# A change to a kernel

A Trainium2 kernel in raw Bass. Each change is traced through the code before it is run; then its result is given, and at the end why.

## The inputs

From the reference program:

~~~python
kernel_name = 'mk_conv_preact_d4_conv_nhwc96_e064d3'
~~~

The reference program's inputs, by name, type and shape:

~~~text
x: float32 [8, 64, 64, 96]
L0_conv_in_proj_w: float32 [384, 96]
L0_conv_conv_w: float32 [192, 1, 3, 3]
L0_conv_conv_b: float32 [192]
L0_conv_x_proj_w: float32 [4, 48, 192]
L0_conv_dt_proj_w: float32 [4, 192, 16]
L0_conv_dt_proj_b: float32 [4, 192]
L0_conv_A_logs: float32 [768, 16]
L0_conv_Ds: float32 [768]
L0_conv_ln_gamma: float32 [192]
L0_conv_ln_beta: float32 [192]
L0_conv_out_proj_w: float32 [96, 192]
L1_conv_in_proj_w: float32 [384, 96]
L1_conv_conv_w: float32 [192, 1, 3, 3]
L1_conv_conv_b: float32 [192]
L1_conv_x_proj_weight: float32 [4, 38, 192]
L1_conv_dt_projs_weight: float32 [4, 192, 6]
L1_conv_dt_projs_bias: float32 [4, 192]
L1_conv_A_logs: float32 [768, 16]
L1_conv_Ds: float32 [768]
L1_conv_out_norm_w: float32 [192]
L1_conv_out_norm_b: float32 [192]
L1_conv_out_proj_w: float32 [96, 192]
L2_conv_in_proj_w: float32 [384, 96]
L2_conv_conv_w: float32 [192, 1, 3, 3]
L2_conv_conv_b: float32 [192]
L2_conv_x_proj_w: float32 [4, 38, 192]
L2_conv_dt_projs_w: float32 [4, 192, 6]
L2_conv_dt_projs_b: float32 [4, 192]
L2_conv_A_logs: float32 [4, 192, 16]
L2_conv_Ds: float32 [4, 192]
L2_conv_ln_g: float32 [192]
L2_conv_ln_b: float32 [192]
L2_conv_out_proj_w: float32 [96, 192]
L3_conv_W_in: float32 [384, 96]
L3_conv_conv_w: float32 [192, 3]
L3_conv_conv_b: float32 [192]
L3_conv_W_x: float32 [38, 192]
L3_conv_W_dt: float32 [192, 6]
L3_conv_b_dt: float32 [192]
L3_conv_A_log: float32 [192, 16]
L3_conv_D: float32 [192]
L3_conv_W_out: float32 [96, 192]
~~~

## The kernel

This version passes the check below. Parts that the changes do not touch are left out, as marked.

~~~python
from contextlib import ExitStack
import numpy as np
import concourse.bass as bass
from concourse import mybir
F32 = mybir.dt.float32
BF16 = mybir.dt.bfloat16
ALU = mybir.AluOpType
ACT = mybir.ActivationFunctionType
P = 128
NBATCH, SIDE, DM = 8, 64, 96
L = SIDE * SIDE
DI = 2 * DM
NS = 16
RMAX = 16
PAIRS = NBATCH // 2
TILES = 3
BANK = 512
BANKS_L = L // BANK
ROWS_PER_BANK = BANK // SIDE
CH = 1024
HALVES = CH // BANK
NCH = L // CH
PAD = SIDE + 2
GN_EPS = LN_EPS = 1e-5
KINDS = ["cross", "snake", "cross", "causal"]
# ... lines 26 to 33 stand in the diff
    if kind != "snake":
        return [(slice(0, SIDE), natural[:, a:b, :])]
    lo, hi = SIDE - 1 - a, SIDE - 1 - b
    flipped = natural[:, lo:(hi if hi >= 0 else None):-1, 1::2]
    return [(slice(0, None, 2), natural[:, a:b, 0::2]), (slice(1, None, 2), flipped)]
def column_order(kind, image):
    if kind != "snake":
        return [(slice(0, SIDE), image.rearrange("p h w -> p w h"))]
    return [(slice(0, None, 2), image[:, 0::2, :].rearrange("p h w -> p w h")),
            (slice(1, None, 2), image[:, 1::2, ::-1].rearrange("p h w -> p w h"))]
def stage_semaphores(nc, ctx, names):
    return {n: ctx.enter_context(nc.semaphore(n)) for n in names.split()}
def clear(nc, sem):
    for s in sem.values():
        nc.sync.sem_clear(s)
    nc.all_engine_barrier()
def to_channels_stage(nc, T, x_in, x_t):
    names = ("tokens_in transposed copied tokens_used stored")
    blocks = L // P
    with ExitStack() as ctx:
        sem = stage_semaphores(nc, ctx, names)
        tokens = ctx.enter_context(nc.sbuf_tensor("tokens", [P, blocks, DM], F32))
        chan = ctx.enter_context(nc.sbuf_tensor("chan", [DM, L], F32))
        ps = ctx.enter_context(nc.psum_tensor("ps_t", [P, 2, BANK], F32))
        with nc.Block() as block:
            @block.sync
            def _(sp):
                with sp.Fori(0, NBATCH) as b:
# ... lines 62 to 67 left out
            def _(pe):
                pe.sem_inc(sem["tokens_used"], 1)
                with pe.Fori(0, NBATCH) as b:
                    pe.wait_ge(sem["tokens_in"], b * 16 + 16)
                    for c in range(BANKS_L):
                        pe.wait_ge(sem["copied"], b * BANKS_L + (c + 1))
                        for j in range(4):
                            mm = pe.transpose(ps[0:DM, c % 2, j * P:(j + 1) * P], tokens[:, 4 * c + j, :],
                                              T["ident"][:, :])
                            if j == 3:
                                mm.then_inc(sem["transposed"], 1)
                    pe.wait_ge(sem["transposed"], b * BANKS_L + BANKS_L)
                    pe.sem_inc(sem["tokens_used"], 1)
            @block.scalar
            def _(act):
                act.sem_inc(sem["copied"], 2)
                act.sem_inc(sem["stored"], 16)
# ... lines 85 to 91 left out
def setup_stage(nc, T, W, layers, neg_a):
    names = ("logs_in exp_done neg_done stored")
    with ExitStack() as ctx:
        sem = stage_semaphores(nc, ctx, names)
        cols = [DIRS[KINDS[n]] * TILES * NS for n in layers]
        logs = [ctx.enter_context(nc.sbuf_tensor(f"logs{n}", [P, c], F32)) for n, c in zip(layers, cols)]
        with nc.Block() as block:
            @block.sync
            def _(sp):
# ... lines 101 to 108 left out
            def _(act):
# ... lines 110 to 113 left out
            def _(dve):
# ... lines 115 to 118 left out
def expand_stage(nc, kind, T, W, x_t, useq, zgate):
    K = DIRS[kind]
# ... lines 121 to 127 left out
    with ExitStack() as ctx:
        sem = stage_semaphores(nc, ctx, names)
        def sb(name, shape, dt=F32):
            return ctx.enter_context(nc.sbuf_tensor(name + W["tag"], shape, dt))
# ... lines 132 to 142 left out
        ps = ctx.enter_context(nc.psum_tensor("ps_e" + W["tag"], [P, 4, BANK], F32))
# ... lines 144 to 151 left out
        with nc.Block() as block:
            @block.sync
            def _(sp):
# ... lines 155 to 178 left out
            def _(pe):
                pe.wait_ge(sem["w_in"], 48)
                with pe.Fori(0, PAIRS) as p:
# ... lines 182 to 189 left out
                    for t in range(TILES):
                        for which in range(2):
                            for c in range(BANKS_L):
                                cols = slice(c * BANK, (c + 1) * BANK)
                                pe.wait_ge(sem["ps_free"], p * PER + (m + 1))
                                o = which * DI
                                if t != 1:
                                    mm = pe.matmul(ps[:, m % 4, :], win[:, o:o + P], xn[:, t // 2, cols],
                                                   start=True, stop=True)
                                else:
                                    for b in range(2):
                                        mm = pe.matmul(ps[64 * b:64 * b + 64, m % 4, :], win[:, o + P:o + DI],
# ... lines 202 to 207 left out
            def _(act):
# ... lines 209 to 214 left out
                with act.Fori(0, PAIRS) as p:
# ... lines 216 to 222 left out
                    def take(t, which):
                        nonlocal m
                        for c in range(BANKS_L):
# ... lines 226 to 234 left out
                            else:
# ... lines 236 to 238 left out
                                dst = zb[:].rearrange("p (h w) -> p h w", w=SIDE)
# ... lines 240 to 242 left out
                                else:
                                    lo = SIDE - 1 - a
                                    hi = lo - ROWS_PER_BANK
# ... lines 246 to 253 left out
                    def first_sequence(t):
# ... lines 255 to 257 left out
                        dst = us[0][:].rearrange("p (h w) -> p h w", w=SIDE)
# ... lines 259 to 272 left out
            def _(dve):
# ... lines 274 to 278 left out
                with dve.Fori(0, PAIRS) as p:
# ... lines 280 to 290 left out
                    dve.tensor_tensor(dev[:], mv[:, :, 0], gmean[:], ALU.subtract).then_inc(sem["small"], 1)
                    dve.wait_ge(sem["small"], p * 5 + 2)
                    dve.tensor_tensor(dev[:], dev[:], dev[:], ALU.mult).then_inc(sem["small"], 1)
                    dve.wait_ge(sem["small"], p * 5 + 3)
                    dve.tensor_tensor(var[:], dev[:], mv[:, :, 1], ALU.add).then_inc(sem["centred"], 1)
                    dve.wait_ge(sem["group_ps"], p * 2 + 2)
                    dve.tensor_scalar(rstd[:], psg[0:DM, 2:4], GN_EPS, None, ALU.add).then_inc(sem["small"], 1)
# ... lines 298 to 300 left out
                    dve.scalar_tensor_tensor(out=nbias[:], in0=gmean[:], scalar=-1.0, in1=rstd[:], op0=ALU.mult,
                                             op1=ALU.mult).then_inc(sem["scale_ready"], 1)
                    for t in range(TILES):
# ... lines 304 to 306 left out
                        for tap in range(TAPS):
# ... lines 308 to 313 left out
                            if tap == 0:
                                dve.tensor_scalar(a, src, w, None, ALU.mult).then_inc(sem["conv_step"], 1)
                            else:
                                dve.wait_ge(sem["conv_step"], p * CONVS + (t * TAPS + tap))
                                dve.scalar_tensor_tensor(out=a, in0=src, scalar=w, in1=a, op0=ALU.mult,
                                                         op1=ALU.add).then_inc(sem["conv_step"], 1)
                        dve.wait_ge(sem["conv_step"], p * CONVS + (t + 1) * TAPS)
                        dve.sem_inc(sem["conv_free"], 1)
            @block.gpsimd
            def _(pool):
                if K == 1:
                    return
                with pool.Fori(0, PAIRS) as p:
                    for t in range(TILES):
                        pool.wait_ge(sem["silu_done"], p * TILES + (t + 3))
                        r = p * (TILES * (K - 1)) + t * (K - 1)
                        pool.wait_ge(sem["seq_out"], p * (16 * K * TILES) + 16 * K * (t + 1))
                        pool.sem_inc(sem["free_seen"], 1)
                        img = us[0][:].rearrange("p (h w) -> p h w", w=SIDE)
                        col = us[1][:].rearrange("p (w h) -> p w h", h=SIDE)
                        for rows, view in column_order(kind, img):
                            ins = pool.tensor_copy(col[:, :, rows], view)
                        ins.then_inc(sem["rotated"], 1)
                        pool.tensor_copy(us[2][:], us[0][:, ::-1]).then_inc(sem["rotated"], 1)
                        pool.wait_ge(sem["rotated"], r + 1)
                        pool.sem_inc(sem["free_seen"], 1)
                        pool.tensor_copy(us[3][:], us[1][:, ::-1]).then_inc(sem["rotated"], 1)
        clear(nc, sem)
def scan_stage(nc, kind, T, W, useq, neg_a, yseq):
    K = DIRS[kind]
# ... lines 344 to 397 stand in the diff
                def load(C, j):
                    sp.dma_start(u[j][:], useq[C].rearrange("t q l -> q t l")).then_inc(sem["x_full"], 16)
                    k = C // (PAIRS * NCH)
                    sp.dma_start(wx[j][:], W["wx"][k]).then_inc(sem["x_full"], 16)
                    sp.dma_start(wdt[j][:], W["wdt"][k]).then_inc(sem["x_full"], 16)
                    sp.dma_start(bdt[j][:], W["bdt"][k]).then_inc(sem["x_full"], 16)
# ... lines 404 to 410 stand in the diff
                load(0, 0)
                sp.dma_start(pick[:], W["pick"].bitcast(BF16)).then_inc(sem["pick_in"], 16)
                stack(0, 0)
# ... lines 414 to 420 stand in the diff
                                stack(C + 1, (q + 1) % 2)
                            sp.wait_ge(sem["y_copied"], C * TILES + (t + 2))
                            j = (q * TILES + t) % 2
                            sp.dma_start(yseq[C, t], ybuf[j][:]).then_inc(sem["y_even"] if j == 0 else sem["y_odd"], 16)
                sp.wait_ge(sem["y_even"], 8 * NC * TILES + 16)
                sp.wait_ge(sem["y_odd"], 8 * NC * TILES + 32)
                sp.wait_ge(sem["x_full"], 80 * (NC + 1))
# ... lines 428 to 699 stand in the diff
                    for e in events:
# ... lines 701 to 707 stand in the diff
    K = DIRS[kind]
    norm = kind != "causal"
    assert not (last and kind == "snake")
    names = ("w_in y_in y_used first_sum paired summed dsum x_in x_free gate_in0 gate_in1 centred_full "
             "squared var_full rooted inverted normed affine gated out_full out_free out_stored x_done "
             "x_stored")
    with ExitStack() as ctx:
        sem = stage_semaphores(nc, ctx, names)
        def sb(name, shape, dt=F32):
            return ctx.enter_context(nc.sbuf_tensor(name + W["tag"], shape, dt))
        yb = [sb(f"yb{k}", [P, L]) for k in range(K)]
        ub = sb("ub", [P, L])
        total = sb("total", [P, TILES, L])
        xr = sb("xr", [DM, 2, L])
# ... lines 722 to 726 left out
        zc = [sb(f"zc{j}", [P, TILES, BANK]) for j in range(2)]
        sq = sb("sq", [P, TILES, BANK])
        root = sb("root", [P, TILES, BANK])
        tn = sb("tn", [P, TILES, BANK])
        ob = sb("ob", [P, 2, 4, DM])
        cent = ctx.enter_context(nc.psum_tensor("cent" + W["tag"], [P, TILES, BANK], F32))
        varp = ctx.enter_context(nc.psum_tensor("varp" + W["tag"], [P, TILES, BANK], F32))
        outp = ctx.enter_context(nc.psum_tensor("outp" + W["tag"], [P, 2, BANK], F32))
        y_v = yseq.rearrange("(k p c) t q l -> k p c t q l", p=PAIRS, c=NCH)
        u_v = useq.rearrange("(k p c) t q l -> k p c t q l", p=PAIRS, c=NCH)
# ... lines 737 to 739 left out
        def store_tokens(sp, p, c):
            sp.wait_ge(sem["x_done"], p * NB + (c + 1))
            for b in range(2):
                sp.dma_start(out[p * 2 + b, c * BANK:(c + 1) * BANK, :].rearrange("(j q) d -> q j d", q=P),
                             ob[:, b]).then_inc(sem["out_stored"], 16)
        def residual(dve, p, c):
# ... lines 746 to 750 left out
            for b in range(2):
# ... lines 752 to 754 left out
                for cols, view in first_order(kind, img, (a, a + ROWS_PER_BANK)):
                    ins = dve.tensor_tensor(view, view, src[:, :, cols], ALU.add)
            ins.then_inc(sem["x_done"], 1)
        with nc.Block() as block:
            @block.sync
            def _(sp):
                for dst, name in ((wo, "wo"), (ds, "ds"), (lng, "lng"), (lnb, "lnb"), (centre_by, "centre"),
                                  (average_by, "average")):
                    sp.dma_start(dst[:], W[name]).then_inc(sem["w_in"], 16)
# ... lines 764 to 774 left out
                        sp.wait_ge(sem["gated"], p * NB + (c + 1))
# ... lines 776 to 791 left out
            def _(pe):
                def mix(dst, src_of, mats, ready_inc):
                    for d in range(TILES):
                        for n, s in enumerate(MATES[d]):
                            mm = pe.matmul(dst[:, d, :], mats[:, s, d, :], src_of(s), start=(n == 0),
# ... lines 797 to 801 left out
                def project(p, c):
                    pe.wait_ge(sem["gated"], p * NB + (c + 3))
# ... lines 804 to 807 left out
                    for b in range(2):
                        half = slice(64 * b, 64 * b + 64)
                        if not last:
                            pe.matmul(outp[0:DM, b, :], wo[:, 2 * b * DM:(2 * b + 1) * DM], tn[:, 2 * b, :],
                                      start=True, stop=False)
                            mm = pe.matmul(outp[0:DM, b, :], wo[half, DM:2 * DM], tn[half, 1, :],
                                           start=False, stop=True)
                        else:
                            for j in range(4):
# ... lines 817 to 821 left out
                                mm = pe.matmul(o, xr[:, b, c * BANK + j * P:c * BANK + (j + 1) * P],
# ... lines 823 to 841 left out
            def _(act):
# ... lines 843 to 850 left out
                            act.activation(root[:], varp[:], ACT.Sqrt, bias=T["eps"][:, 0:1]).then_inc(sem["rooted"], 1)
# ... lines 852 to 863 left out
            def _(dve):
# ... lines 865 to 874 left out
                with dve.Fori(0, PAIRS) as p:
                    dve.wait_ge(sem["gated"], p * NB + 2)
                    for t in range(TILES):
# ... lines 878 to 880 left out
                        def add(view, acc_view, i, done=False):
# ... lines 882 to 911 left out
            def _(pool):
                pool.sem_inc(sem["gated"], 2)
# ... lines 914 to 932 left out
                        pool.tensor_tensor(tn[:], src, zc[c % 2][:], ALU.mult).then_inc(sem["gated"], 1)
        clear(nc, sem)
def build(nc, args, out, layers=(0, 1, 2, 3)):
# ... lines 936 to 945 left out
    with ExitStack() as ctx:
        T = {}
        for name, shape, dt in (("ident", [P, P], F32), ("group", [DM, DM], F32),
                                ("eps", [P, 1], F32), ("zeros", [P, TILES * NS], F32)):
            T[name] = ctx.enter_context(nc.sbuf_tensor(f"t_{name}", shape, dt))
        loaded = ctx.enter_context(nc.semaphore("tables_in"))
        filled = ctx.enter_context(nc.semaphore("tables_filled"))
        with nc.Block() as block:
            @block.sync
            def _(sp):
# ... lines 956 to 959 left out
            def _(dve):
# ... lines 961 to 973 left out
def constants():
# ... lines 975 to 979 left out
    one = 0x3F80
    pick = np.zeros((3, 2, NS, TILES, NS, P), np.uint16)
# ... lines 982 to 992 left out
def layer_arrays(n, w):
    K = DIRS[KINDS[n]]
    xp, dt, db, al, dsk = w["xp"], w["dt"], w["db"], w["al"], w["ds"]
    R = dt.shape[2]
    wx = np.zeros((K, P, TILES, 96), np.float32)
    wdt = np.zeros((K, 32, TILES, P), np.float32)
# ... lines 999 to 1050 left out
~~~

## The check

Each version is built for the chip and then run in the instruction-level simulator with its race detector on. The run must end, and the outputs must be finite and agree with the reference within bounds. A version can fail by a data race, a semaphore race, a deadlock, NaN or inf, wrong values, a read of memory that it has not written, or a refusal by the build. The simulator fills memory that was never written with NaN and refuses most reads of bytes that still belong to an earlier tile.

## Change 1, to the kernel above

~~~diff
--- before.py
+++ after.py
@@ -26,8 +26,11 @@
 DIRS = {"cross": 4, "snake": 4, "causal": 1}
 STEPS = TILES * NS
 LAST_USE = (2, 1, 3)
-LAG, C_LAG = 4, 3
-XDBL_AFTER, DELTA_AFTER = 2, 6
+LAG, C_LAG, AHEAD, RING = 6, 4, 2, 3
+XDBL_AFTER = [(0, 11), (1, 1)]
+DELTA_AFTER = [(1, 7), (1, 13), (2, 3)]
+LOGS_AT = (2, 8)
+FINISH_AT = 10
 STORE_AT = 1
 def first_order(kind, natural, rows=(0, SIDE)):
     a, b = rows
@@ -344,54 +347,53 @@
     G = K * PAIRS
     NC = G * NCH
     BODY_CHUNKS = 2
-    BS = BODY_CHUNKS * STEPS
-    BT = BODY_CHUNKS * TILES
     events = []
     for q in range(BODY_CHUNKS):
         for t in range(TILES):
             for n in range(NS):
                 events.append(("step", q, t, n))
-                if t == TILES - 1 and n == XDBL_AFTER:
-                    events.append(("xdbl", q + 1, 0, 0))
-                if n == DELTA_AFTER:
-                    events.append(("delta", q + (t + 1) // TILES, (t + 1) % TILES, 0))
+                if (t, n) in XDBL_AFTER:
+                    events.append(("xdbl", q + 1, XDBL_AFTER.index((t, n)), 0))
+                if (t, n) in DELTA_AFTER:
+                    events.append(("delta", q + 1, DELTA_AFTER.index((t, n)), 0))
     NE = len(events)
+    EC = NE // BODY_CHUNKS
+    PRE = HALVES + TILES
+    step_at = [v for v, e in enumerate(events) if e[0] == "step"]
+    BS = len(step_at)
     def step_of(e):
         return e[1] * STEPS + e[2] * NS + e[3]
-    names = ("pick_in x_full b_full c_full b_multiplied c_copied decay_ready h_ready state_saved "
-             "state_zeroed gated reduced delta_full raw_ready clamped exp_ready log_ready softplus_step "
+    def projections_after(s):
+        return range(step_at[s] + 1, step_at[s + 1]) if s + 1 < len(step_at) else ()
+    def ahead(s, k, C0):
+        v = step_at[(s + k) % BS]
+        return events[v], C0 + BODY_CHUNKS * ((s + k) // BS), v
+    names = ("pick_in x_full slot_full c_full b_multiplied c_copied decay_ready h_ready state_saved "
+             "state_zeroed gated reduced raw_ready clamped exp_ready log_ready excess_step final_step "
              "delta_ready du_ready split_hi dts_ready rest_ready split_mid split_lo stacked y_copied "
              "y_even y_odd zeroed")
     with ExitStack() as ctx:
         sem = stage_semaphores(nc, ctx, names)
         def sb(name, shape, dt=F32):
             return ctx.enter_context(nc.sbuf_tensor(name + W["tag"], shape, dt))
+        def ring(name, n, shape=(P, CH), dt=F32):
+            return [sb(f"{name}{j}", list(shape), dt) for j in range(n)]
         pick = sb("pick", [96, TILES, NS, P], BF16)
-        u = [sb(f"u{j}", [P, TILES, CH]) for j in range(2)]
-        wx = [sb(f"wx{j}", [P, TILES, 96]) for j in range(2)]
-        wdt = [sb(f"wdt{j}", [32, TILES, P]) for j in range(2)]
-        bdt = [sb(f"bdt{j}", [P, TILES]) for j in range(2)]
-        na = [sb(f"na{j}", [P, TILES * NS]) for j in range(2)]
-        bc = [sb(f"bc{j}", [96, 2, CH], BF16) for j in range(2)]
+        u, wx, wdt = ring("u", 2, (P, TILES, CH)), ring("wx", 2, (P, TILES, 96)), ring("wdt", 2, (32, TILES, P))
+        bdt, na, bc = ring("bdt", 2, (P, TILES)), ring("na", 2, (P, TILES * NS)), ring("bc", 2, (96, 2, CH), BF16)
         hi, mid, lo = (sb(n, [64, CH], BF16) for n in ("hi", "mid", "lo"))
         rest = sb("rest", [64, CH])
-        dts = [sb(f"dts{j}", [32, CH]) for j in range(2)]
-        raw, clamp, ex, ln, one = (sb(n, [P, CH]) for n in ("raw", "clamp", "ex", "ln", "one"))
-        delta = [sb(f"delta{j}", [P, CH]) for j in range(2)]
-        du = [sb(f"du{j}", [P, CH]) for j in range(2)]
-        decay = [sb(f"decay{j}", [P, CH]) for j in range(2)]
-        dbu = [sb(f"dbu{j}", [P, CH]) for j in range(2)]
-        h = [sb(f"h{j}", [P, CH]) for j in range(3)]
-        csb = [sb(f"csb{j}", [P, CH]) for j in range(2)]
-        gh = [sb(f"gh{j}", [P, CH]) for j in range(2)]
+        dts = ring("dts", 2, (32, CH))
+        raw, ex, one = ring("raw", TILES), ring("ex", TILES), ring("one", TILES)
+        delta, du, ybuf = ring("delta", 2), ring("du", 2), ring("ybuf", 2)
+        decay, dbu, h, csb, gh = (ring(n, RING) for n in ("decay", "dbu", "h", "csb", "gh"))
         state = sb("state", [P, TILES * NS])
-        nothing = sb("nothing", [P, 1])
-        ybuf = [sb(f"ybuf{j}", [P, CH]) for j in range(2)]
         slot = [ctx.enter_context(nc.psum_tensor(f"slot{j}" + W["tag"], [P, CH], F32)) for j in range(2)]
         psc = ctx.enter_context(nc.psum_tensor("psc" + W["tag"], [P, CH], F32))
         psy = ctx.enter_context(nc.psum_tensor("psy" + W["tag"], [P, CH], F32))
-        def halves():
-            return [slice(a * BANK, (a + 1) * BANK) for a in range(HALVES)]
+        HALF = [slice(a * BANK, (a + 1) * BANK) for a in range(HALVES)]
+        def slot_of(v):
+            return slot[(v + PRE) % 2]
         with nc.Block() as block:
             @block.sync
             def _(sp):
@@ -404,7 +406,7 @@
                     sp.dma_start(na[j][:], neg_a[k]).then_inc(sem["x_full"], 16)
                 def stack(C, j):
                     for n, (part, ready) in enumerate([(hi, sem["split_hi"]), (mid, sem["split_mid"]), (lo, sem["split_lo"])]):
-                        sp.wait_ge(ready, C + 1)
+                        sp.wait_ge(ready, C * HALVES + HALVES)
                         for s in range(2):
                             sp.dma_start(bc[j][32 * n:32 * n + 32, s, :], part[32 * s:32 * s + 32, :])\
                                 .then_inc(sem["stacked"], 16)
@@ -414,7 +416,7 @@
                 with sp.Fori(0, NC // BODY_CHUNKS) as i:
                     for q in range(BODY_CHUNKS):
                         C = i * BODY_CHUNKS + q
-                        sp.wait_ge(sem["h_ready"], C * STEPS + 2)
+                        sp.wait_ge(sem["h_ready"], C * STEPS + RING)
                         load((C + 1) % NC, (q + 1) % 2)
                         for t in range(TILES):
                             if t == TILES - 1:
@@ -428,272 +430,280 @@
                 sp.wait_ge(sem["stacked"], 96 * (NC + 1))
             @block.tensor
             def _(pe):
-                def x_dbl(C, j, slot_j):
-                    pe.wait_ge(sem["x_full"], C * 80 + 80)
-                    for cols in halves():
-                        for t in range(TILES):
-                            mm = pe.matmul(slot[slot_j][0:96, cols], wx[j][:, t, :], u[j][:, t, cols],
-                                           start=(t == 0), stop=(t == TILES - 1))
-                    mm.then_inc(sem["b_full"], 1)
                 def wait_released(e, C0):
-                    kind_, q, t, n = e
-                    if kind_ == "step":
+                    what, q, t, n = e
+                    if what == "step":
                         pe.wait_ge(sem["b_multiplied"], C0 * STEPS + (step_of(e) + 1))
-                    elif kind_ == "delta":
+                    elif what == "delta":
                         pe.wait_ge(sem["raw_ready"], C0 * TILES + (q * TILES + t + 1))
                     else:
-                        pe.wait_ge(sem["dts_ready"], C0 + (q + 1))
-                        pe.wait_ge(sem["rest_ready"], C0 + (q + 1))
-                def issue(e, C0, v):
-                    kind_, q, t, n = e
-                    if kind_ == "xdbl":
-                        x_dbl(C0 + q, q % 2, v % 2)
-                    elif kind_ == "delta":
-                        pe.wait_ge(sem["dts_ready"], C0 + (q + 1))
-                        for cols in halves():
-                            mm = pe.matmul(slot[v % 2][:, cols], wdt[q % 2][:, t, :], dts[q % 2][:, cols],
+                        pe.wait_ge(sem["dts_ready"], C0 * HALVES + (q * HALVES + t + 1))
+                        pe.wait_ge(sem["rest_ready"], C0 * HALVES + (q * HALVES + t + 1))
+                def fill(e, C0, v):
+                    what, q, t, n = e
+                    dst = slot_of(v)
+                    if what == "xdbl":
+                        pe.wait_ge(sem["x_full"], C0 * 80 + 80 * (q + 1))
+                        for s in range(TILES):
+                            mm = pe.matmul(dst[0:96, HALF[t]], wx[q % 2][:, s, :], u[q % 2][:, s, HALF[t]],
+                                           start=(s == 0), stop=(s == TILES - 1))
+                    elif what == "delta":
+                        pe.wait_ge(sem["dts_ready"], C0 * HALVES + HALVES * (q + 1))
+                        for cols in HALF:
+                            mm = pe.matmul(dst[:, cols], wdt[q % 2][:, t, :], dts[q % 2][:, cols],
                                            start=True, stop=True)
-                        mm.then_inc(sem["b_full"], 1)
                     else:
                         if t == 0 and n == 0:
                             pe.wait_ge(sem["stacked"], C0 * 96 + 96 * (q + 1))
-                        for cols in halves():
-                            mm = pe.matmul(slot[v % 2][:, cols], pick[:, t, n, :], bc[q % 2][:, 0, cols],
+                        for cols in HALF:
+                            mm = pe.matmul(dst[:, cols], pick[:, t, n, :], bc[q % 2][:, 0, cols],
                                            start=True, stop=True)
-                        mm.then_inc(sem["b_full"], 1)
+                    mm.then_inc(sem["slot_full"], 1)
                 def broadcast_c(e, C0):
-                    kind_, q, t, n = e
-                    if kind_ != "step":
-                        return
+                    what, q, t, n = e
                     pe.wait_ge(sem["c_copied"], C0 * STEPS + (step_of(e) + 1))
-                    for cols in halves():
+                    for cols in HALF:
                         mm = pe.matmul(psc[:, cols], pick[:, t, n, :], bc[q % 2][:, 1, cols],
                                        start=True, stop=True)
                     mm.then_inc(sem["c_full"], 1)
                 def reduce(e, C0):
-                    kind_, q, t, n = e
-                    if kind_ != "step":
-                        return
-                    S = C0 * STEPS + step_of(e)
-                    pe.wait_ge(sem["gated"], S + 4)
+                    what, q, t, n = e
+                    s = step_of(e)
+                    pe.wait_ge(sem["gated"], C0 * STEPS + (s + 1 + RING))
                     if n == 0:
                         pe.wait_ge(sem["y_copied"], C0 * TILES + (q * TILES + t + 1))
-                    for cols in halves():
-                        mm = pe.matmul(psy[:, cols], T["ident"][:, :], gh[step_of(e) % 2][:, cols],
+                    for cols in HALF:
+                        mm = pe.matmul(psy[:, cols], T["ident"][:, :], gh[s % RING][:, cols],
                                        start=(n == 0), stop=(n == NS - 1), skip_group_check=True)
                     mm.then_inc(sem["reduced"], 1)
                 pe.wait_ge(sem["zeroed"], 1)
-                for cols in halves():
+                for cols in HALF:
                     mm = pe.matmul(psy[:, cols], T["ident"][:, :], gh[0][:, cols], start=True, stop=True)
-                mm.then_inc(sem["reduced"], 2)
-                issue(("xdbl", 0, 0, 0), 0, 0)
-                issue(("delta", 0, 0, 0), 0, 1)
+                mm.then_inc(sem["reduced"], RING)
+                pre = [("xdbl", 0, a, 0) for a in range(HALVES)] + [("delta", 0, t, 0) for t in range(TILES)]
+                first = pre + events[:LAG]
                 pe.wait_ge(sem["pick_in"], 16)
-                for v in range(LAG):
-                    if v < 2:
-                        wait_released([("xdbl", 0, 0, 0), ("delta", 0, 0, 0)][v], 0)
-                    else:
-                        wait_released(events[v - 2], 0)
-                    issue(events[v], 0, v)
-                    if v < C_LAG:
-                        broadcast_c(events[v], 0)
-                with pe.Fori(0, G * NCH // BODY_CHUNKS) as i:
+                for j, e in enumerate(first):
+                    if j >= 2:
+                        wait_released(first[j - 2], 0)
+                    fill(e, 0, j - PRE)
+                    if PRE <= j < PRE + C_LAG:
+                        broadcast_c(e, 0)
+                with pe.Fori(0, NC // BODY_CHUNKS) as i:
                     C0 = i * BODY_CHUNKS
-                    for v in range(NE):
-                        reduce(events[v], C0)
-                        w = v + C_LAG
-                        broadcast_c(events[w % NE], C0 + BODY_CHUNKS * (w // NE))
+                    for v, e in enumerate(events):
+                        if e[0] == "step":
+                            reduce(e, C0)
+                            c, Cc, _ = ahead(step_of(e), C_LAG, C0)
+                            broadcast_c(c, Cc)
                         w = v + LAG
-                        prev = events[(w - 2) % NE]
-                        wait_released(prev, C0 + BODY_CHUNKS * ((w - 2) // NE))
-                        issue(events[w % NE], C0 + BODY_CHUNKS * (w // NE), w)
+                        wait_released(events[(w - 2) % NE], C0 + BODY_CHUNKS * ((w - 2) // NE))
+                        fill(events[w % NE], C0 + BODY_CHUNKS * (w // NE), w)
             @block.vector
             def _(dve):
                 def multiply(e, C0, v):
-                    _, q, t, n = e
+                    what, q, t, n = e
                     s = step_of(e)
-                    S = C0 * STEPS + s
                     T_ = q * TILES + t
-                    dve.wait_ge(sem["b_full"], C0 * (NE // BODY_CHUNKS) + (v + 3))
+                    dve.wait_ge(sem["slot_full"], C0 * EC + (v + 1 + PRE))
                     if n == 0:
                         dve.wait_ge(sem["du_ready"], C0 * TILES + (T_ + 1))
-                    dve.wait_ge(sem["h_ready"], S + 1)
-                    dve.tensor_tensor(dbu[s % 2][:], du[T_ % 2][:], slot[v % 2][:], ALU.mult)\
+                    dve.wait_ge(sem["h_ready"], C0 * STEPS + (s + 1))
+                    dve.tensor_tensor(dbu[s % RING][:], du[T_ % 2][:], slot_of(v)[:], ALU.mult)\
                         .then_inc(sem["b_multiplied"], 1)
                 def scan(e, C0, g):
-                    _, q, t, n = e
+                    what, q, t, n = e
                     s = step_of(e)
-                    S = C0 * STEPS + s
-                    dve.wait_ge(sem["decay_ready"], S + 1)
-                    dve.wait_ge(sem["b_multiplied"], S + 1)
-                    dve.wait_ge(sem["gated"], S + 1)
-                    dve.wait_ge(sem["state_saved"], S + 1)
+                    S = C0 * STEPS
+                    dve.wait_ge(sem["decay_ready"], S + (s + 1))
+                    dve.wait_ge(sem["b_multiplied"], S + (s + 1))
+                    dve.wait_ge(sem["gated"], S + (s + 1))
+                    dve.wait_ge(sem["state_saved"], S + (s + 1))
                     if q == 0 and t == 0 and n == 0:
                         dve.wait_ge(sem["state_zeroed"], g + 1)
                     k = t * NS + n
-                    dve.tensor_tensor_scan(h[s % 3][:], decay[s % 2][:], dbu[s % 2][:], state[:, k:k + 1],
+                    dve.tensor_tensor_scan(h[s % RING][:], decay[s % RING][:], dbu[s % RING][:], state[:, k:k + 1],
                                            ALU.mult, ALU.add).then_inc(sem["h_ready"], 1)
-                def remainder(C, v):
-                    dve.wait_ge(sem["split_hi"], C + 1)
-                    dve.tensor_tensor(rest[:], slot[v % 2][0:64, :], hi[:], ALU.subtract).then_inc(sem["rest_ready"], 1)
-                def last_part(C):
-                    dve.wait_ge(sem["split_mid"], C + 1)
-                    dve.tensor_tensor(lo[:], rest[:], mid[:], ALU.subtract).then_inc(sem["split_lo"], 1)
-                def clamp_raw(TT):
+                def remainder(H0, a, v):
+                    dve.wait_ge(sem["split_hi"], H0 + 1)
+                    dve.tensor_tensor(rest[:, HALF[a]], slot_of(v)[0:64, HALF[a]], hi[:, HALF[a]], ALU.subtract)\
+                        .then_inc(sem["rest_ready"], 1)
+                def last_part(H0, a):
+                    dve.wait_ge(sem["split_mid"], H0 + 1)
+                    dve.tensor_tensor(lo[:, HALF[a]], rest[:, HALF[a]], mid[:, HALF[a]], ALU.subtract)\
+                        .then_inc(sem["split_lo"], 1)
+                def clamp(TT, t):
                     dve.wait_ge(sem["raw_ready"], TT + 1)
-                    dve.tensor_scalar(clamp[:], raw[:], 30.0, None, ALU.min).then_inc(sem["clamped"], 1)
+                    dve.tensor_scalar(ex[t][:], raw[t][:], 30.0, None, ALU.min).then_inc(sem["clamped"], 1)
+                def one_plus(TT, t):
+                    dve.wait_ge(sem["exp_ready"], TT + 1)
+                    dve.tensor_scalar(one[t][:], ex[t][:], 1.0, 1.0, ALU.min, ALU.add).then_inc(sem["excess_step"], 1)
+                def rounded(TT, t):
+                    dve.wait_ge(sem["excess_step"], TT * 2 + 1)
+                    dve.scalar_tensor_tensor(out=one[t][:], in0=one[t][:], scalar=1.0, in1=ex[t][:],
+                                             op0=ALU.subtract, op1=ALU.subtract).then_inc(sem["excess_step"], 1)
+                def log_corrected(TT, t):
+                    dve.wait_ge(sem["log_ready"], TT + 1)
+                    dve.wait_ge(sem["excess_step"], TT * 2 + 2)
+                    dve.scalar_tensor_tensor(out=one[t][:], in0=one[t][:], scalar=-1.2e-7, in1=ex[t][:],
+                                             op0=ALU.max, op1=ALU.subtract).then_inc(sem["final_step"], 1)
                 def softplus(TT, T_):
-                    dve.wait_ge(sem["exp_ready"], TT + 1)
-                    dve.tensor_scalar(one[:], ex[:], 1.0, 1.0, ALU.min, ALU.add).then_inc(sem["softplus_step"], 1)
-                    dve.wait_ge(sem["softplus_step"], TT * 3 + 1)
-                    dve.scalar_tensor_tensor(out=one[:], in0=one[:], scalar=1.0, in1=ex[:], op0=ALU.subtract,
-                                             op1=ALU.subtract).then_inc(sem["softplus_step"], 1)
-                    dve.wait_ge(sem["softplus_step"], TT * 3 + 2)
-                    dve.wait_ge(sem["log_ready"], TT + 1)
-                    dve.scalar_tensor_tensor(out=one[:], in0=one[:], scalar=-1.2e-7, in1=ln[:], op0=ALU.max,
-                                             op1=ALU.subtract).then_inc(sem["softplus_step"], 1)
-                    dve.wait_ge(sem["softplus_step"], TT * 3 + 3)
-                    dve.scalar_tensor_tensor(out=delta[T_ % 2][:], in0=one[:], scalar=-1.0, in1=raw[:],
+                    t = T_ % TILES
+                    dve.wait_ge(sem["final_step"], TT + 1)
+                    dve.scalar_tensor_tensor(out=delta[T_ % 2][:], in0=one[t][:], scalar=-1.0, in1=raw[t][:],
                                              op0=ALU.mult, op1=ALU.max).then_inc(sem["delta_ready"], 1)
-                dve.sem_inc(sem["h_ready"], 2)
+                dve.sem_inc(sem["h_ready"], RING)
                 dve.memset(gh[0][:], 0.0).then_inc(sem["zeroed"], 1)
-                remainder(0, 0)
-                last_part(0)
-                clamp_raw(0)
+                for a in range(HALVES):
+                    remainder(a, a, a - PRE)
+                    last_part(a, a)
+                for t in range(TILES):
+                    clamp(t, t)
+                    one_plus(t, t)
+                    rounded(t, t)
+                log_corrected(0, 0)
                 softplus(0, 0)
-                multiply(events[0], 0, 0)
+                for k in range(AHEAD):
+                    multiply(events[step_at[k]], 0, step_at[k])
                 per_g = NCH // BODY_CHUNKS
                 with dve.Fori(0, G) as g:
                     with dve.Fori(0, per_g) as half:
                         C0 = (g * per_g + half) * BODY_CHUNKS
-                        for v, e in enumerate(events):
-                            if e[0] == "xdbl":
-                                remainder(C0 + e[1], v)
-                                continue
-                            if e[0] == "delta":
-                                clamp_raw(C0 * TILES + (e[1] * TILES + e[2]))
-                                continue
-                            _, q, t, n = e
-                            w = v + 1
-                            while events[w % NE][0] != "step":
-                                w += 1
-                            multiply(events[w % NE], C0 + BODY_CHUNKS * (w // NE), w % NE)
+                        for s, v in enumerate(step_at):
+                            e = events[v]
+                            what, q, t, n = e
+                            multiply(*ahead(s, AHEAD, C0))
+                            for w in projections_after(s + AHEAD - 1):
+                                if events[w][0] == "xdbl":
+                                    remainder(C0 * HALVES + (events[w][1] * HALVES + events[w][2]), events[w][2], w)
                             scan(e, C0, g)
-                            if t == TILES - 1 and n == XDBL_AFTER + 2:
-                                last_part(C0 + (q + 1))
-                            if n == DELTA_AFTER + 3:
-                                T_ = q * TILES + t + 1
+                            for w in projections_after(s):
+                                if events[w][0] == "delta":
+                                    clamp(C0 * TILES + (events[w][1] * TILES + events[w][2]), events[w][2])
+                            for a in range(HALVES):
+                                if (t, n - 2) == XDBL_AFTER[a]:
+                                    last_part(C0 * HALVES + ((q + 1) * HALVES + a), a)
+                            for d in range(TILES):
+                                if (t, n - 2) == DELTA_AFTER[d]:
+                                    one_plus(C0 * TILES + ((q + 1) * TILES + d), d)
+                                if (t, n - 3) == DELTA_AFTER[d]:
+                                    rounded(C0 * TILES + ((q + 1) * TILES + d), d)
+                            T_ = q * TILES + t + 1
+                            if n == FINISH_AT:
+                                log_corrected(C0 * TILES + T_, T_ % TILES)
+                            if n == FINISH_AT + 1:
                                 softplus(C0 * TILES + T_, T_)
-                dve.wait_ge(sem["b_full"], NC // BODY_CHUNKS * NE + 2 + LAG - 1)
+                dve.wait_ge(sem["slot_full"], NC * EC + PRE + LAG - 1)
                 dve.sem_inc(sem["b_multiplied"], 1)
             @block.scalar
             def _(act):
-                def decay_of(e, C0):
-                    _, q, t, n = e
+                def decay_of(e, C0, v):
+                    what, q, t, n = e
                     s = step_of(e)
                     if n == 0:
                         act.wait_ge(sem["delta_ready"], C0 * TILES + (q * TILES + t + 1))
                     act.wait_ge(sem["h_ready"], C0 * STEPS + (s + 1))
                     k = t * NS + n
-                    act.activation(decay[s % 2][:], delta[(q * TILES + t) % 2][:], ACT.Exp,
+                    act.activation(decay[s % RING][:], delta[(q * TILES + t) % 2][:], ACT.Exp,
                                    scale=na[q % 2][:, k:k + 1]).then_inc(sem["decay_ready"], 1)
-                def copy_c(e, C0):
+                def copy_c(e, C0, v):
                     s = step_of(e)
-                    S = C0 * STEPS + s
-                    act.wait_ge(sem["c_full"], S + 1)
-                    act.wait_ge(sem["gated"], S + 2)
-                    act.copy(csb[s % 2][:], psc[:]).then_inc(sem["c_copied"], 1)
-                def save(e, C0):
-                    s = step_of(e)
-                    k = e[2] * NS + e[3]
-                    act.wait_ge(sem["h_ready"], C0 * STEPS + (s + 3))
-                    act.copy(state[:, k:k + 1], h[s % 3][:, CH - 1:CH]).then_inc(sem["state_saved"], 1)
-                def copy_projected(C, v, j):
-                    act.wait_ge(sem["b_full"], v)
-                    act.copy(hi[:], slot[j][0:64, :]).then_inc(sem["split_hi"], 1)
-                    act.copy(dts[C[1] % 2][:], slot[j][64:96, :]).then_inc(sem["dts_ready"], 1)
-                def second_part(C):
-                    act.wait_ge(sem["rest_ready"], C + 1)
-                    act.copy(mid[:], rest[:]).then_inc(sem["split_mid"], 1)
-                def add_bias(v, j, t, par):
-                    act.wait_ge(sem["b_full"], v)
-                    act.activation(raw[:], slot[j][:], ACT.Identity, bias=bdt[par][:, t:t + 1])\
+                    act.wait_ge(sem["c_full"], C0 * STEPS + (s + 1))
+                    act.wait_ge(sem["gated"], C0 * STEPS + (s + 1))
+                    act.copy(csb[s % RING][:], psc[:]).then_inc(sem["c_copied"], 1)
+                def save(s, C0):
+                    k = s % STEPS
+                    act.wait_ge(sem["h_ready"], C0 * STEPS + (s + 1 + RING))
+                    act.copy(state[:, k:k + 1], h[s % RING][:, CH - 1:CH]).then_inc(sem["state_saved"], 1)
+                def copy_projected(C0, q, a, v):
+                    act.wait_ge(sem["slot_full"], C0 * EC + (v + 1 + PRE))
+                    act.copy(hi[:, HALF[a]], slot_of(v)[0:64, HALF[a]]).then_inc(sem["split_hi"], 1)
+                    act.copy(dts[q % 2][:, HALF[a]], slot_of(v)[64:96, HALF[a]]).then_inc(sem["dts_ready"], 1)
+                def second_part(H0, a):
+                    act.wait_ge(sem["rest_ready"], H0 + 1)
+                    act.copy(mid[:, HALF[a]], rest[:, HALF[a]]).then_inc(sem["split_mid"], 1)
+                def add_bias(C0, q, t, v):
+                    act.wait_ge(sem["slot_full"], C0 * EC + (v + 1 + PRE))
+                    act.activation(raw[t][:], slot_of(v)[:], ACT.Identity, bias=bdt[q % 2][:, t:t + 1])\
                         .then_inc(sem["raw_ready"], 1)
-                def exp_log(TT):
+                def exponential(TT, t):
                     act.wait_ge(sem["clamped"], TT + 1)
-                    act.activation(ex[:], clamp[:], ACT.Exp).then_inc(sem["exp_ready"], 1)
-                    act.wait_ge(sem["exp_ready"], TT + 1)
-                    act.activation(ln[:], ex[:], ACT.Ln, bias=1.0).then_inc(sem["log_ready"], 1)
+                    act.activation(ex[t][:], ex[t][:], ACT.Exp).then_inc(sem["exp_ready"], 1)
+                def logarithm(TT, t):
+                    act.wait_ge(sem["excess_step"], TT * 2 + 2)
+                    act.activation(ex[t][:], ex[t][:], ACT.Ln, bias=1.0).then_inc(sem["log_ready"], 1)
                 def copy_y(C0, T_):
                     j = (T_ + 1) % 2
-                    act.wait_ge(sem["reduced"], C0 * STEPS + (T_ * NS + 2))
+                    act.wait_ge(sem["reduced"], C0 * STEPS + (T_ * NS + RING))
                     stores = sem["y_even"] if j == 0 else sem["y_odd"]
                     act.wait_ge(stores, C0 * (8 * TILES) + (8 * T_ + (8 if j == 0 else 16)))
                     act.copy(ybuf[j][:], psy[:]).then_inc(sem["y_copied"], 1)
                 act.sem_inc(sem["c_copied"], 1)
-                act.sem_inc(sem["state_saved"], 3)
+                act.sem_inc(sem["state_saved"], RING)
                 act.sem_inc(sem["y_even"], 16)
                 act.sem_inc(sem["y_odd"], 32)
-                copy_projected((0, 0), 1, 0)
-                second_part(0)
-                add_bias(2, 1, 0, 0)
-                exp_log(0)
-                decay_of(events[0], 0)
+                for a in range(HALVES):
+                    copy_projected(0, 0, a, a - PRE)
+                    second_part(a, a)
+                for t in range(TILES):
+                    add_bias(0, 0, t, HALVES + t - PRE)
+                    exponential(t, t)
+                for t in range(TILES):
+                    logarithm(t, t)
+                for k in range(AHEAD):
+                    decay_of(events[step_at[k]], 0, 0)
+                copy_c(events[0], 0, 0)
                 per_g = NCH // BODY_CHUNKS
                 with act.Fori(0, G) as g:
-                    act.wait_ge(sem["h_ready"], g * (NCH * STEPS) + 2)
-                    act.wait_ge(sem["state_saved"], g * (NCH * STEPS) + 3)
+                    act.wait_ge(sem["h_ready"], g * (NCH * STEPS) + RING)
+                    act.wait_ge(sem["state_saved"], g * (NCH * STEPS) + RING)
                     act.copy(state[:], T["zeros"][:, 0:TILES * NS]).then_inc(sem["state_zeroed"], 1)
                     with act.Fori(0, per_g) as half:
                         C0 = (g * per_g + half) * BODY_CHUNKS
-                        act.activation(nothing[:], T["eps"][:], ACT.Ln)
-                        for v, e in enumerate(events):
-                            full = C0 * (NE // BODY_CHUNKS) + (v + 3)
-                            if e[0] == "xdbl":
-                                copy_projected((C0 + e[1], e[1]), full, v % 2)
-                                continue
-                            if e[0] == "delta":
-                                add_bias(full, v % 2, e[2], e[1] % 2)
-                                continue
-                            _, q, t, n = e
-                            w = v + 1
-                            while events[w % NE][0] != "step":
-                                w += 1
-                            decay_of(events[w % NE], C0 + BODY_CHUNKS * (w // NE))
-                            copy_c(e, C0)
-                            if step_of(e) > 0:
-                                u_ = v - 1
-                                while events[u_][0] != "step":
-                                    u_ -= 1
-                                save(events[u_], C0)
+                        for s, v in enumerate(step_at):
+                            what, q, t, n = events[v]
+                            for w in projections_after(s + AHEAD - 1):
+                                if events[w][0] == "xdbl":
+                                    copy_projected(C0, events[w][1], events[w][2], w)
+                                else:
+                                    add_bias(C0, events[w][1], events[w][2], w)
+                            copy_c(*ahead(s, 1, C0))
+                            decay_of(*ahead(s, AHEAD, C0))
+                            if s > 0:
+                                save(s - 1, C0)
                             if n == STORE_AT:
-                                T_ = q * TILES + t
-                                copy_y(C0, T_)
-                            if t == TILES - 1 and n == XDBL_AFTER + 1:
-                                second_part(C0 + (q + 1))
-                            if n == DELTA_AFTER + 1:
-                                exp_log(C0 * TILES + (q * TILES + t + 1))
-                        save(events[NE - 1], C0)
-                act.wait_ge(sem["c_full"], NC * STEPS + 1)
-                act.wait_ge(sem["gated"], NC * STEPS + 3)
-                act.sem_inc(sem["c_copied"], C_LAG - 1)
+                                copy_y(C0, q * TILES + t)
+                            for a in range(HALVES):
+                                if (t, n - 1) == XDBL_AFTER[a]:
+                                    second_part(C0 * HALVES + ((q + 1) * HALVES + a), a)
+                            for d in range(TILES):
+                                if (t, n - 1) == DELTA_AFTER[d]:
+                                    exponential(C0 * TILES + ((q + 1) * TILES + d), d)
+                            if (t, n) == LOGS_AT:
+                                for d in range(TILES):
+                                    logarithm(C0 * TILES + ((q + 1) * TILES + d), d)
+                        save(BS - 1, C0)
+                act.wait_ge(sem["c_full"], NC * STEPS + 2)
+                act.wait_ge(sem["gated"], NC * STEPS + RING)
+                act.sem_inc(sem["c_copied"], C_LAG - 2)
                 copy_y(NC, 0)
             @block.gpsimd
             def _(pool):
                 def gate(e, C0):
                     s = step_of(e)
-                    S = C0 * STEPS + s
-                    pool.wait_ge(sem["h_ready"], S + 3)
-                    pool.wait_ge(sem["c_copied"], S + 2)
-                    pool.wait_ge(sem["reduced"], S + 1)
-                    pool.tensor_tensor(gh[s % 2][:], h[s % 3][:], csb[s % 2][:], ALU.mult).then_inc(sem["gated"], 1)
+                    S = C0 * STEPS
+                    pool.wait_ge(sem["h_ready"], S + (s + 1 + RING))
+                    pool.wait_ge(sem["c_copied"], S + (s + 2))
+                    pool.wait_ge(sem["reduced"], S + (s + 1))
+                    pool.tensor_tensor(gh[s % RING][:], h[s % RING][:], csb[s % RING][:], ALU.mult)\
+                        .then_inc(sem["gated"], 1)
                 def delta_u(C0, T_):
                     q, t = T_ // TILES, T_ % TILES
                     pool.wait_ge(sem["delta_ready"], C0 * TILES + (T_ + 1))
-                    pool.wait_ge(sem["x_full"], (C0 + q) * 80 + 80)
+                    pool.wait_ge(sem["x_full"], C0 * 80 + 80 * (q + 1))
                     pool.tensor_tensor(du[T_ % 2][:], delta[T_ % 2][:], u[q % 2][:, t, :], ALU.mult)\
                         .then_inc(sem["du_ready"], 1)
-                pool.sem_inc(sem["gated"], 3)
+                pool.sem_inc(sem["gated"], RING)
                 delta_u(0, 0)
                 with pool.Fori(0, NC // BODY_CHUNKS) as i:
                     C0 = i * BODY_CHUNKS
@@ -701,7 +711,7 @@
                         if e[0] != "step":
                             continue
                         gate(e, C0)
-                        if e[3] == DELTA_AFTER + 4:
+                        if e[3] == FINISH_AT + 2:
                             delta_u(C0, e[1] * TILES + e[2] + 1)
         clear(nc, sem)
 def merge_stage(nc, kind, T, W, useq, yseq, zgate, x_t, out, last):
~~~

### Trace

1. The hunks, in order.
   - Constants: LAG 6, C_LAG 4, AHEAD 2, RING 3. `XDBL_AFTER` becomes two (t, n) places and `DELTA_AFTER` three. `LOGS_AT` and `FINISH_AT` are new.
   - Events: two half-width `xdbl` and three `delta` events per chunk. Semaphore `slot_full` replaces `b_full`, and `excess_step` and `final_step` replace `softplus_step`.
   - SBUF: `raw`, `ex`, `one` get TILES buffers each; `decay`, `dbu`, `h`, `csb`, `gh` get three each; `clamp`, `ln`, `nothing` go.
   - SP: `stack` waits count halves; `load` waits `C * STEPS + RING`.
   - PE: prologue of PRE = 5 projections, then LAG fills; `reduce` and `broadcast_c` run at steps only.
   - DVE: multiply is two steps ahead; softplus is split into `clamp`, `one_plus`, `rounded`, `log_corrected`, `softplus`.
   - ACT: projections early, `exponential` and `logarithm` separate.
   - Pool: `gate` with ring indices, `delta_u` at n = 12.

2. Space. Per partition in bytes: pick 12288, u 24576, wx 2304, wdt 3072, bdt 24, na 384, bc 8192, hi/mid/lo 6144, rest 4096, dts 8192, raw/ex/one 36864, delta/du/ybuf 24576, five rings 61440, state 192. The sum is 192344. The Trainium skill's SBUF page gives about 208 KiB usable, 212992, so the remainder exceeds 20000 for the small tables. PSUM is four tensors of two banks, all eight banks, as before.

3. Slot numbering. A chunk has 48 steps and 5 projections, so EC = 53, NE = 106. `slot_of(v)` is `slot[(v + PRE) % 2]`, and NE is even, so it repeats over trips. Prologue fill j uses slot j % 2 and waits for `first[j - 2]`. In the loop, fill w = v + 6 waits for event v + 4, the previous user of that slot. The consumers' wait `C0 * EC + (v + 1 + PRE)` gives 6 for event 0, which is the sixth fill. The counts agree.

4. Does the prologue start? ACT copies half 0 of the projection and DVE takes the remainder after `split_hi`. ACT's `dts` copy may still be reading partitions 64:96 while DVE reads 0:64; these are different quadrants, which the Trainium skill's PSUM page says do not collide. Three deltas follow: DVE's `clamp(t)`, `one_plus(t)`, `rounded(t)` run in full for t = 0, 1, 2. `excess_step` reaches 6. `logarithm(t)` waits for 2, 4, 6 and is met. `log_corrected(0, 0)` and `softplus(0, 0)` follow, and two multiplies wait for slot_full 6 and 7. PE's later prologue fills wait for multiplies 0 to 3; the last needs DVE trip 1, whose scan 0 needs only decay 0, initial credits and the zeroed state. The start closes.

5. Rings at a middle step s. Multiply s needs `h_ready` s + 1, with 3 initial credits, so scan s - 3 is done: right for `dbu[s % 3]`. Scan s needs `gated` and `state_saved` s + 1, so gate and save s - 3 are done: right for `h`. Gate s needs `reduced` s + 1, so reduction s - 3: right for `gh`. `copy_c` needs `gated` s + 1, so gate s - 3: right for `csb`. Gate s needs `c_copied` s + 2, one initial credit, so copy s is done. PE at step s waits at most for multiply s + 4, in DVE trip s + 2, which needs scan s + 1 first; its inputs are already filled. No cycle here.

6. Reuse of `raw[t]`. `raw[2]` is last read by softplus at (1, 11) and rewritten by ACT near (2, 2). ACT's `decay_of` step (2, 0), issued in trip (1, 14), waits for that softplus through `delta_ready`. `raw[1]` and `raw[0]` are covered likewise by the decays of (1, 0) and (0, 0). Closed.

7. Of the softplus parts in the loop, for the next chunk, `exponential`, `one_plus` and `rounded` are fired by comparing (t, n - k) with `DELTA_AFTER`. n runs 0 to 15, because events are made by `for n in range(NS)` with NS = 16.
   - `clamp`: events after (1, 7), (1, 13), (2, 3). All exist.
   - `exponential`, n - 1: (1, 8), (1, 14), (2, 4). All exist.
   - `one_plus`, n - 2: (1, 9), (1, 15), (2, 5). All exist.
   - `rounded`, n - 3: (1, 10), (1, 16), (2, 6).

   Is (1, 16) ever met? The test is `if (t, n - 3) == DELTA_AFTER[d]:` with `DELTA_AFTER[1] = (1, 13)`, which needs t = 1 and n = 16. n stops at 15, and the next step has t = 2, n = 0, which compares as (2, -3). So `rounded` for d = 1 is never emitted inside the loop.

8. Consequence in counts, first chunk, C0 = 0, q = 0. The prologue leaves `excess_step` at 6. (1, 9): `one_plus(3)` raises it to 7. (1, 10): `rounded(3)` waits 3 * 2 + 1 = 7 and raises it to 8. (1, 15): `one_plus(4)` raises it to 9. `rounded(4)` is absent. (2, 5): `one_plus(5)` raises it to 10. (2, 6): `rounded(5)` waits `TT * 2 + 1` = 11. The value is 10. Only `one_plus` and `rounded` increment this semaphore, and both sit on the DVE queue behind this wait. DVE stops in step 38 of the first chunk.

9. Could another engine release it? ACT never increments `excess_step`; it only waits on it, and its `logarithm(4)` at (2, 8) would itself need 10. Without DVE there are no more scans, so `h_ready` stalls, then ACT decays, Pool gates and PE reductions stop. Nothing breaks the wait.

10. Remaining places before that point. The two halves of `hi`, `mid`, `lo` are separately counted, `last_part` sits at (0, 13) and (1, 3), and `stack` for the next chunk waits `C * HALVES + HALVES`, so 4 for chunk 1. `hi` is rewritten only after PE's `stacked` wait, which precedes the fill that ACT waits for. `load` waits for all scans of the previous chunk, so its `u`, `na` and weights are no longer in use. `du` and `delta` alternate under `du_ready` and `delta_ready`. No earlier race appears.

11. Weighing. The ring counts, slots and space close. The dropped `rounded` at n = 16 is certain on every schedule and leaves the DVE waiting for 11 with 10 in the semaphore in the first chunk of the first scan stage. Forecast: a hang.

Verdict before the run: it deadlocks (chance of passing: 2 in 100).

### Result

The version deadlocked.

~~~text
DeadlockException: Deadlock detected!
simulate(): machine quiescent with 20 timeline(s) still parked — deadlock:
  Core 0: DVE waits for an instruction of its own.
  The program has branches, so an instruction said to be still to come may never run.
  Core 0: DVE is stuck at I-3291 (TensorScalarPtr, kernel.py:543): excess_step (Sem151) is 10 and must be >= 11. DVE I-3099 (TensorScalarPtr, kernel.py:540) adds 1 on each pass of its loop, and DVE is stuck in that loop at I-3291; 9 more instructions would add to it.
  Core 0: ACT is stuck at I-4570 (Activation, kernel.py:607): h_ready (Sem142) is 42 and must be >= 43. DVE I-2761 (TensorScalarPtr, kerne
~~~

## Trying a fix

Steps 7 and 8 found this: `excess_step` is 10, short of 11, because `(1, 13)` loses `rounded` at n = 16. `(1, 12)` restores it. A second count is short: the tail releases one multiply, but LAG 6 with AHEAD 2 leaves two.

~~~diff
--- before.py
+++ after.py
@@ -29,5 +29,5 @@
 LAG, C_LAG, AHEAD, RING = 6, 4, 2, 3
 XDBL_AFTER = [(0, 11), (1, 1)]
-DELTA_AFTER = [(1, 7), (1, 13), (2, 3)]
+DELTA_AFTER = [(1, 7), (1, 12), (2, 3)]
 LOGS_AT = (2, 8)
 FINISH_AT = 10
@@ -594,6 +594,6 @@
                             if n == FINISH_AT + 1:
                                 softplus(C0 * TILES + T_, T_)
-                dve.wait_ge(sem["slot_full"], NC * EC + PRE + LAG - 1)
-                dve.sem_inc(sem["b_multiplied"], 1)
+                dve.wait_ge(sem["slot_full"], NC * EC + PRE + LAG - 2)
+                dve.sem_inc(sem["b_multiplied"], LAG - 2 - AHEAD)
             @block.scalar
             def _(act):
~~~

`rounded(4)` now falls at (1, 15), so `excess_step` reaches 12 before `logarithm`. EC and slot parity stay. At the end PE needs NC * STEPS + 4 multiplies while DVE has made NC * STEPS + 2; two credits after fill PRE + LAG - 2 release both fills. The moved projection still precedes its readers, and `raw[1]` is free by then. Space is unchanged. The remaining risk is a race that the early stop hid. Chance of passing: 85 in 100.

The patched version passed the check.

The run confirms both edits together; neither was run alone, and the patched version was not run on a chip. It cures the faults without added order. It gives up only the `(1, 13)` place: one projection comes a step earlier. Issuing `rounded` under `n - 2`, behind `one_plus`, is another place to mend. "EC and slot parity stay" is too wide: EC stays 53, but the d = 1 projection and step (1, 13) exchange slots.

## Why change 1 failed

The rule, from the trace: the last offset compared with a `DELTA_AFTER` entry must still give an n inside `range(NS)`. Before the change the last softplus part stood at `DELTA_AFTER + 3`, n = 9, well inside.

The tail has its own rule: DVE's closing credits must be at least the step multiplies that the last PE fills wait for, less those already made ahead, and the wait before them must not count a fill that needs them. PE waits for `LAG - 2` of them. With LAG 4 and one multiply ahead, one credit after all fills but one was enough. With LAG 6 and AHEAD 2, PE stops at `slot_full` NC * EC + 9, while the unpatched line waits for + 10.

A chip would hang too: by the code every increment that is left stands behind the wait on the same queue, and the Trainium skill's hang page names unsatisfiable waits.

The trace in hindsight. The forecast was right. Step 7 decided it, by carrying each n - k comparison to the end of `range(NS)`, and step 8's count is what the message prints. Step 4 has one slip: with trips counted from 0, as step 5 counts them, multiply 3 is in trip 1 but scan 0, which it needs, is in trip 0; the start closes all the same. Step 5 follows a middle step only, and step 10 limits itself to places before the hang, so the short tail credit went unexamined. The failing run shows that the prologue starts, as step 4 held, and that nothing stops DVE before step 38. The patched version ran through the later trips and the tail as well, with no race reported. No run had the first edit without the second, so the tail fault rests on the count.

To carry over. When software-pipelined work is placed by comparing a loop index minus an offset with a table entry, check that entry plus the largest offset stays inside the loop. When the lookahead changes, recount the final credits for the last fills.
